# A change to a kernel

A Trainium2 kernel in raw Bass. Each change is traced through the code before it is run; then its result is given, and at the end why.

## The inputs

From the reference program:

~~~python
kernel_name = 'mk_gnn_preln_d4_gnn_r8_d6eeb2'
~~~

The reference program's inputs, by name, type and shape:

~~~text
x: float32 [1250, 512]
src: int32 [21250]
dst: int32 [21250]
edge_attr_128: float32 [21250, 128]
edge_weight: float32 [21250]
edge_weight1: float32 [21250, 1]
L0_gnn_W_self: float32 [512, 512]
L0_gnn_W_neigh: float32 [512, 512]
L0_gnn_bias: float32 [512]
L0_gnn_gamma: float32 [512]
L0_gnn_beta: float32 [512]
L1_gnn_W1: float32 [512, 256]
L1_gnn_b1: float32 [256]
L1_gnn_W2: float32 [256, 512]
L1_gnn_b2: float32 [512]
L2_gnn_W1: float32 [512, 640]
L2_gnn_b1: float32 [512]
L2_gnn_W2: float32 [512, 512]
L2_gnn_b2: float32 [512]
L2_gnn_W_ih: float32 [1536, 512]
L2_gnn_W_hh: float32 [1536, 512]
L2_gnn_b_ih: float32 [1536]
L2_gnn_b_hh: float32 [1536]
L2_gnn_gamma: float32 [512]
L2_gnn_beta: float32 [512]
L2_gnn_run_mean: float32 [512]
L2_gnn_run_var: float32 [512]
L3_gnn_W: float32 [512, 512]
L3_gnn_b: float32 [512]
~~~

## The kernel

This version passes the check below. Parts that the changes do not touch are left out, as marked.

~~~python
from contextlib import ExitStack
import numpy as np
import concourse.bass as bass
from concourse import mybir
F32 = mybir.dt.float32
I32 = mybir.dt.int32
F32R = mybir.dt.float32r
BF16 = mybir.dt.bfloat16
ALU = mybir.AluOpType
ACT = mybir.ActivationFunctionType
AX_X = mybir.AxisListType.X
P = 128
N = 1250
E = 21250
# ... lines 15 to 17 left out
NT = -(-N // P)
# ... lines 19 to 22 left out
COL = 8
USED = JV + 1
J = -(-USED // COL) * COL
PAIR = 2 * P
CELLS = NT * NT
CELL_CHUNKS = (E + CELLS * (P - 1)) // P
CELL_CHUNKS += CELL_CHUNKS % 2
DST_PAIRS = -(-((E + NT * (PAIR - 1)) // PAIR) // 4) * 4
DST_CHUNKS = 2 * DST_PAIRS
AW = CELLS * P
SPARE = 2
SPAN = 512 // (CELLS + 1)
SPANS = -(-J // SPAN)
# ... lines 36 to 41 left out
WIDE = 2 * GROUP
WHOLE = 3
# ... lines 44 to 55 left out
def build_gnn(nc, x_in, src_in, dst_in, attr_in, w_in, w1_in, w_self, w_neigh, b0, gamma0, beta0,
# ... lines 57 to 70 left out
    ys_dram = nc.dram_tensor("ys", (P, NT * D), F32, kind="Internal").ap()
    adj3_dram = nc.dram_tensor("adj3", (P, AW), F32, kind="Internal").ap()
    w1e_dram = nc.dram_tensor("wt_w1e", (P, D), F32, kind="Internal").ap()
    with ExitStack() as ctx:
        def sb(name, shape, dt=F32):
            return ctx.enter_context(nc.sbuf_tensor(name, shape, dt))
        def sem(name):
            return ctx.enter_context(nc.semaphore(name))
# ... lines 79 to 95 left out
        arena = sb("arena", [P, 2 * AW + 3 * NT * D])
# ... lines 97 to 111 left out
        idx2 = sb("idx2", [P, J], I32)
        pay2 = sb("pay2", [P, J, 2])
        ident = sb("ident", [P, P])
# ... lines 115 to 129 left out
        gidx = sb("gidx", [P, 2 * SPAN], I32)
        cring = tiles[:, 3, 0:2 * SPAN * 4].rearrange("p (a c w) -> p a c w", a=2, c=SPAN)
        pb = [ctx.enter_context(nc.psum_tensor(f"pb{n}", [P, 512], F32)) for n in range(8)]
        adj3 = adj.rearrange("p (m c d) -> p m c d", m=2, c=CELLS)
# ... lines 134 to 142 stand in the diff
            a = adj[:, scur[0]:scur[0] + words]
            scur[0] += words
            return a if dt is F32 else a.bitcast(dt)
        oh1 = sort_part(B1 * SPAN * SPANS // 2, BF16).rearrange("p (j b) -> p j b", j=SPAN * SPANS)
        sums1 = sort_part(B1 * SPANS // 2, BF16).rearrange("p (g b) -> p g b", g=SPANS)
        more1 = sort_part(B1 * SPAN // 2 + 1, BF16)[:, 0:B1 * SPAN].rearrange("p (g b) -> p g b", g=SPAN)
        picked = sort_part(2 * SPAN * B1).rearrange("p (a j b) -> p a j b", a=2, j=SPAN)
        row_of = sort_part(SPANS * P // 2, BF16).rearrange("p (g m) -> p g m", g=SPANS)
        later = sort_part((P + SPANS) // 2 + 1, BF16)
        below = sort_part(P // 2, BF16)
        base_b = sort_part(B1 // 2, BF16)
        oh = sort_part(B2 * J // 2, BF16).rearrange("p (b j) -> p b j", b=B2)
        cs = sort_part(B2 * J // 2, BF16).rearrange("p (b j) -> p b j", b=B2)
        sel = sort_part(B2 * J)
# ... lines 157 to 160 left out
        def temp(words, dt=F32):
            a = xf[:, cursor[0]:cursor[0] + words]
            cursor[0] += words
            return a if dt is F32 else a.bitcast(dt)
        srci, dsti = temp(J, I32), temp(J, I32)
        t_i = temp(J, I32)
        t_j = temp(J, I32)
        st_f, dt_f = temp(J), temp(J)
# ... lines 169 to 180 stand in the diff
        ptot = temp(B2)
        pcum = temp(B2)
        before = temp(B1)
        base_i = temp(B1, I32)
        base_t = temp(B1, I32)
        cnts = temp(B1)
        cnti = temp(B1, I32)
        nsup = temp(B1)
        endp = temp(B1)
        offs = temp(B1)
        pidx = temp(3)
        cmp_t = temp(B1)
# ... lines 193 to 207 left out
        early = adj[:, 0:6 * D].rearrange("p (b f) -> p b f", b=6)
# ... lines 209 to 258 left out
        cell_zeros = (CELL_CHUNKS + SPARE) * 4 // CELL_ZEROS
        dst_zeros = (DST_CHUNKS + SPARE) * EW // DST_ZEROS
        assert max(cell_zeros, dst_zeros) <= COL * EW
        assert cell_zeros * CELL_ZEROS == (CELL_CHUNKS + SPARE) * 4 and dst_zeros * DST_ZEROS == (DST_CHUNKS + SPARE) * EW
# ... lines 263 to 266 left out
                    [ws_high[:, 1, k] for k in range(KT)],
                    [low[:, k * D:(k + 1) * D] for k in range(KT)],
                    [low[:, KT * D:(KT + 1) * D], spare_high[:, 8], ering_high[:, 0], ering_high[:, 1]]]
        loaded = sem("loaded")
# ... lines 271 to 282 stand in the diff
        wt_stored = [sem(f"wt_stored{k}") for k in range(2)]
        vec_loaded = sem("vec_loaded")
        const_ready = sem("const_ready")
        zero_ready = sem("zero_ready")
# ... lines 287 to 290 left out
        order_ready = [sem(f"order_ready{k}") for k in range(2)]
# ... lines 292 to 297 left out
        for_dve, dve_read = sem("for_dve"), sem("dve_read")
# ... lines 299 to 360 left out
        h1_jobs = ["deg0", "deg1", ("h1T", 0)]
        for t in range(NT):
            h1_jobs += ([("h1T", t + 1)] if t + 1 < NT else []) + [("g1", t)]
        act_jobs += h1_jobs + [("a1T", t) for t in range(NT)]
# ... lines 365 to 371 stand in the diff
                order += ([(a, t + 2)] if t + 2 < NT else []) + [(y, t)]
            return order
        dve_jobs += [("y0", t) for t in range(NT)]
        dve_jobs += [("x1", t) for t in range(NT)] + sums_then("a1", "y1")
        dve_jobs += [("p2", t) for t in range(NT)]
        for t in range(NT):
            dve_jobs += [("hn", t), ("r", t), ("z", t), ("in", t)]
        dve_jobs += sums_then("agg3", "y3")
        V = numbered(dve_jobs)
# ... lines 381 to 396 left out
        def dve_bank(job):
            return pb[4 + V[job] % 4]
# ... lines 399 to 409 left out
        def _(sp):
# ... lines 411 to 413 left out
            sp.wait_ge(const_ready, 1)
# ... lines 415 to 440 left out
            for k, v in enumerate((b0, gamma0, beta0)):
                sp.dma_start(vec[:, k], v.rearrange("(a f) -> a f", a=1).to_broadcast([P, D])).then_inc(vec_loaded, 16)
# ... lines 443 to 451 left out
            for t in range(1, NT + 2):
# ... lines 453 to 455 left out
                if t >= 2:
                    sp.wait_ge(dve_read, V[("ys", t - 2)] + 1)
                    sp.dma_start(ys_dram[:, (t - 2) * D:(t - 1) * D], ye[:, t % 2]).then_inc(ye_stored[t % 2], 16)
            sp.wait_ge(c_scattered[0], 16 * SPAN * (SPANS // 2))
            sp.wait_ge(c_scattered[1], 16 * (USED - SPAN * (SPANS // 2)))
            sp.dma_start(free[:, 0:CELL_CHUNKS * 4],
                         cell_rows.rearrange("(p c) w -> p (c w)", p=P)[:, 0:CELL_CHUNKS * 4]).then_inc(cells_loaded, 16)
# ... lines 463 to 467 left out
            sp.wait_ge(for_dve, V[("ys", NT - 1)] + 1)
# ... lines 469 to 471 left out
            sp.wait_ge(dve_read, V[("ys", NT - 1)] + 1)
# ... lines 473 to 488 left out
            sp.wait_ge(block_added, CELL_CHUNKS)
# ... lines 490 to 513 left out
            sp.wait_ge(for_dve, V[("a1", NT - 1)] + 1)
            sp.dma_start(b1_v, b1_2.rearrange("(a f) -> a f", a=1).to_broadcast([P, D])).then_inc(b1_loaded, 16)
            for v, row in ((bx_v, b_ih[0:D]), (by_v, b_ih[D:2 * D]), (bz_v, b_ih[2 * D:3 * D]),
                           (bw_v, b_hh[2 * D:3 * D]), (sc_v, gamma2), (sh_v, beta2)):
                sp.dma_start(v, row.rearrange("(a f) -> a f", a=1).to_broadcast([P, D])).then_inc(vec2_loaded, 16)
            sp.dma_start(mean_v, mean2.rearrange("(a f) -> a f", a=1).to_broadcast([P, D])).then_inc(vec2_loaded, 16)
# ... lines 520 to 523 left out
            sp.dma_start(var_v, var2.rearrange("(a f) -> a f", a=1).to_broadcast([P, D])).then_inc(vec2_loaded, 16)
            sp.dma_start(vec[:, 0], b_hh[0:D].rearrange("(a f) -> a f", a=1).to_broadcast([P, D])).then_inc(vec2_loaded, 16)
            sp.dma_start(vec[:, 1], b_hh[D:2 * D].rearrange("(a f) -> a f", a=1).to_broadcast([P, D])).then_inc(vec2_loaded, 16)
            edge_t = dst_rows.rearrange("(p c) w -> p c w", p=P)
            def rows_turn(i, n=WIDE, between=None):
                for q in range(n // 4):
                    at_least(sp, turned, WIDE * i + 4 * q - 12)
                    sp.sem_inc(rows_passed, 1)
                    at_least(sp, msg_added, WIDE * i + 4 * q - 12)
                    sp.sem_inc(rows_passed, 1)
                    at_least(sp, hot_ready, WIDE * i + 4 * q - 12)
                    sp.sem_inc(rows_passed, 1)
# ... lines 536 to 538 left out
            for t in range(NT):
# ... lines 540 to 543 left out
                sp.wait_ge(dve_read, V[("p2", t)] + 1)
# ... lines 545 to 549 left out
            whole = DST_CHUNKS // WIDE
# ... lines 551 to 557 left out
            sp.dma_start(vec[:, 2], b_3.rearrange("(a f) -> a f", a=1).to_broadcast([P, D])).then_inc(vec_loaded, 16)
            sp.wait_ge(for_dve, V[("hn", NT - 1)] + 1)
# ... lines 560 to 574 left out
        def _(pool):
            def passed():
                pool.sem_inc(pool_passed, 1)
            nc.gpsimd.memset(srci, 0)
            nc.gpsimd.memset(dsti, NT * P)
            nc.gpsimd.memset(wt_t, 0.0)
            nc.gpsimd.memset(w1t_t, 0.0).then_inc(const_ready, 1)
            nc.gpsimd.iota(iob_f, [[1, J]], base=0, channel_multiplier=0,
                           allow_small_or_imprecise_dtypes=True)
            nc.gpsimd.iota(pidx, [[P, 3]], base=0, channel_multiplier=1,
                           allow_small_or_imprecise_dtypes=True).then_inc(iota_ready, 1)
            nc.gpsimd.memset(ident[:], 1.0).then_inc(const_ready, 1)
            nc.gpsimd.memset(tri, 1.0).then_inc(const_ready, 1)
            pool.wait_ge(const_ready, 3)
            nc.gpsimd.affine_select(out=ident[:], in_=ident[:], compare_op=ALU.is_equal, fill=0.0, base=0,
                                    pattern=[[1, P]], channel_multiplier=-1).then_inc(const_ready, 1)
            nc.gpsimd.affine_select(out=tri, in_=tri, compare_op=ALU.is_gt, fill=0.0, base=0,
                                    pattern=[[1, P]], channel_multiplier=-1).then_inc(const_ready, 1)
            nc.gpsimd.iota(iota1[:], [[1, P]], base=1, channel_multiplier=0,
                           allow_small_or_imprecise_dtypes=True).then_inc(const_ready, 1)
            nc.gpsimd.memset(onesq, 1.0)
            nc.gpsimd.memset(apart, 1.0)
# ... lines 597 to 606 stand in the diff
            for d in range(1, SPAN):
                nc.gpsimd.tensor_tensor(apart[:, d - 1, :, d:], cell5[:, :, d:], cell5[:, :, 0:SPAN - d],
                                        ALU.subtract).then_inc(own_apart, 1)
            pool.wait_ge(own_equal, 2)
            same = apart.rearrange("p d g j -> p d (g j)")
            nc.gpsimd.tensor_tensor(own, same[:, 0], same[:, 1], ALU.add).then_inc(own_ready, 1)
# ... lines 613 to 619 left out
            def index_span(i, a, n=SPAN):
                at_least(pool, c_scattered[a], 16 * SPAN * i)
                passed()
                c = bass.ds(SPAN * (2 * i + a), n)
                nc.gpsimd.tensor_copy(cring[:, a, 0:n], pay1[:, c, :])
                nc.gpsimd.tensor_copy(gidx[:, SPAN * a:SPAN * a + n], idx1[:, c]).then_inc(cells_indexed, 1)
            def scatter_span(i, a, prepare_next, n=SPAN):
                pool.wait_ge(cells_indexed, 2 * i + a + 1)
                passed()
                for k in range(n):
                    nc.gpsimd.indirect_dma_start(cell_rows[:, :], bass.IndirectOffsetOnAxis(gidx[:, SPAN * a + k:SPAN * a + k + 1], 0),
# ... lines 631 to 634 left out
            for n in range(2):
                pool.wait_ge(order_ready[0], n + 1)
# ... lines 637 to 639 left out
            for n in range(2, len(BATCHES) - 1):
                first, last = BATCHES[n] // 2, BATCHES[n + 1] // 2 - 1
                final = n == len(BATCHES) - 2
                pool.wait_ge(order_ready[0], n + 1)
# ... lines 644 to 651 left out
            pool.wait_ge(order_ready[1], 1)
# ... lines 653 to 656 left out
            def prepare_edges(i, q):
# ... lines 658 to 661 left out
                nc.gpsimd.tensor_copy(gidx[:, 4 * q:4 * q + 4], idx2[:, c]).then_inc(edges_indexed, 1)
            def edges_there(i, q, last=False):
                pool.wait_ge(e_loaded[q], 16 * i + (32 if last and q else 16))
# ... lines 665 to 672 left out
            def weights_turn(i, with_column=None, chunks=TURN):
                for q in range(chunks // 2):
                    pool.wait_ge(dst_hot, TURN // 2 * i + q + 1)
                    hot = ohd(2 * q, 2)
                    nc.gpsimd.tensor_tensor(hot[:, :, 1:3], hot[:, :, 0:1].to_broadcast([P, 2, 2, P]),
                                            cellm[:, bass.ds(TURN * i + 2 * q, 2), 2:4].unsqueeze(3).to_broadcast([P, 2, 2, P]),
                                            ALU.mult).then_inc(weighted, 1)
# ... lines 680 to 723 left out
        def _(act):
# ... lines 725 to 734 left out
            act.wait_ge(own_apart, SPAN - 1)
# ... lines 736 to 778 left out
            for t in range(NT):
                if t >= 2:
                    act.wait_ge(for_dve, V[("ys", t - 2)] + 1)
# ... lines 782 to 805 left out
            for t in range(NT):
# ... lines 807 to 822 left out
                if t == 2 * KT:
                    act.wait_ge(for_dve, V[("y0", NT - 1)] + 1)
# ... lines 825 to 827 left out
            act.wait_ge(for_dve, V[("y0", NT - 1)] + 1)
# ... lines 829 to 832 left out
            nc.scalar.dma_start(vec[:, 1], b2_1.rearrange("(a f) -> a f", a=1).to_broadcast([P, D])).then_inc(vec_loaded, 16)
# ... lines 834 to 837 left out
            nc.scalar.dma_start(vec[:, 0, 0:DH], b1_1.rearrange("(a f) -> a f", a=1).to_broadcast([P, DH])).then_inc(vec_loaded, 16)
            def turned1(t):
                if t >= 2:
                    act.wait_ge(for_dve, V[("y1", t - 2)] + 1)
# ... lines 842 to 845 left out
            def h2_turned(t):
                act.wait_ge(for_dve, V[("p2", t - 2)] + 1)
                copy_job(("h2T", t), flat(h2T_high[:, t % 2]))
            turned1(0)
            for t in range(NT):
                if t + 1 < NT:
                    turned1(t + 1)
                if t == NT - 2:
                    act.wait_ge(for_dve, V[("a1", NT - 1)] + 1)
# ... lines 855 to 895 left out
            def high_of_turned(kind, t):
                if t:
                    act.wait_ge(for_dve, V[("hn" if kind == "hgT" else "in", t - 1)] + 1)
# ... lines 899 to 903 left out
            def high_matrix(t):
                act.wait_ge(adj3_loaded[t % 2], 16 * (t // 2 + 1))
                if t >= 2:
                    act.wait_ge(for_dve, V[("agg3", t - 2)] + 1)
# ... lines 908 to 912 left out
            act.wait_ge(summed, DST_CHUNKS)
# ... lines 914 to 918 left out
            for t in range(NT):
# ... lines 920 to 926 left out
                if t == NT - 1:
                    act.wait_ge(for_dve, V[("z", t)] + 1)
# ... lines 929 to 933 left out
                if t == NT - 1:
                    act.wait_ge(for_dve, V[("in", t)] + 1)
# ... lines 936 to 941 left out
            def turned3(t):
                if t >= 2:
                    act.wait_ge(for_dve, V[("y3", t - 2)] + 1)
# ... lines 945 to 954 left out
        def _(pe):
# ... lines 956 to 958 left out
            def to_dve(job):
                at_least(pe, dve_read, V[job] - 3)
                return dve_bank(job)
# ... lines 962 to 967 left out
            def sort_products(job, cols):
                b = to_dve(job)
                nc.tensor.matmul(b[:, 0:cols], tri, ptot[:, 0:cols], start=True, stop=True)
                nc.tensor.matmul(b[:, 128:128 + cols], onesq, ptot[:, 0:cols], start=True, stop=True).then_inc(for_dve, 1)
            def linear(job, parts, wide):
                b, done = (to_dve(job), for_dve) if job in V else (to_act(job), for_act)
# ... lines 974 to 980 left out
            def turn_weights(n):
                pe.wait_ge(raw_loaded[n % 2], 16 * (n // 2 + 1))
                for k in range(5 if n == 0 else KT):
                    b = to_act(("w", n, k))
                    f = (k * P) % 640
                    for o in range(KT):
                        ins = nc.tensor.transpose(b[:, o * P:(o + 1) * P], wst[:, n % 2, o, f:f + P], ident[:])
                    ins.then_inc(for_act, 1)
            def columns(g):
# ... lines 990 to 1001 stand in the diff
                pe.wait_ge(sums1_ready, n + 1)
                nc.tensor.matmul(b[:, 0:(last - first) * B1], below, sums1[:, first:last].rearrange("p g b -> p (g b)"),
                                 start=True, stop=False)
                for g in range(first, last):
# ... lines 1006 to 1037 stand in the diff
            def fold(gate, products):
                for k in products:
                    job = ("m", gate, k) if k < KT else ("c", gate)
                    b = to_act(job)
                    for o in range(KT):
                        left = w2_raw[:, o, k * P:(k + 1) * P] if k < KT else b2_wide[:, o]
                        ins = nc.tensor.matmul(b[:], left, ih_turned[:, gate, o], start=o == 0, stop=o == KT - 1)
                    ins.then_inc(for_act, 1)
# ... lines 1046 to 1053 stand in the diff
            pe.wait_ge(totals_ready, 1)
            sort_products("prefix2", B2)
            fold(2, range(2, KT + 1))
            pe.wait_ge(sorted_all, 1)
            b = to_dve("tables")
            nc.tensor.matmul(b[0:1, 0:P], tabf[:, 0:1], ident[:], start=True, stop=True)
            nc.tensor.matmul(b[0:1, P:2 * P], tabf[:, 1:2], ident[:], start=True, stop=True)
            nc.tensor.matmul(b[0:1, 2 * P:3 * P], tabf[:, 2:3], ident[:], start=True, stop=True)
            nc.tensor.matmul(b[0:1, 3 * P:4 * P], tabf[:, 3:4], ident[:], start=True, stop=True).then_inc(for_dve, 1)
            def build_blocks():
                def turn(i, chunks=TURN):
                    for k in range(chunks):
# ... lines 1066 to 1072 left out
                with pe.Fori(1, CELL_CHUNKS // TURN) as i:
# ... lines 1074 to 1087 left out
            def sum_neighbours(job, blocks_of, rows_of, wide):
# ... lines 1089 to 1092 left out
                ins.then_inc(for_dve, 1)
            def sum0(t, tiles_of):
# ... lines 1095 to 1098 left out
                if tiles_of[-1] == NT - 1:
                    ins.then_inc(for_dve, 1)
# ... lines 1101 to 1106 left out
            pe.wait_ge(block_added, CELL_CHUNKS)
# ... lines 1108 to 1140 left out
            def turn1(t):
                pe.wait_ge(dve_read, V[("a1", t)] + 1)
# ... lines 1143 to 1156 left out
            def linear_parts(job, left_high, left_low, right_high, right_low):
# ... lines 1158 to 1162 left out
                ins.then_inc(for_dve, 1)
# ... lines 1164 to 1170 left out
            pe.wait_ge(dve_read, V[("p2", NT - 1)] + 1)
            def t_edges(i, k):
# ... lines 1173 to 1175 left out
                nc.tensor.transpose(pb[k % 2][:, 0:P], edge_rows(k)[:, 0, 0:DE], ident[:]).then_inc(turned, 1)
# ... lines 1177 to 1181 left out
            def s_edges(i, k):
                c = WIDE * i + k
                whole = k % 4 == WHOLE
# ... lines 1185 to 1230 left out
            def three_products(t, job, parts, b, first, last):
# ... lines 1232 to 1239 left out
                if last:
                    ins.then_inc(for_dve, 1)
# ... lines 1242 to 1253 left out
            def sum_rows3(t, rows_of, first, last):
# ... lines 1255 to 1263 left out
                if last:
                    ins.then_inc(for_dve, 1)
            def sum_neighbours3(t):
                sum_rows3(t, FIRST_ROWS + [NT - 1], True, True)
            def turn3(t):
                pe.wait_ge(dve_read, V[("agg3", t)] + 1)
# ... lines 1270 to 1285 left out
        def _(dve):
            chain = [0]
            def link(ins):
                chain[0] += 1
                ins.then_inc(step, 1)
                dve.wait_ge(step, chain[0])
# ... lines 1292 to 1314 stand in the diff
                first, last = SUMMED[n], SUMMED[n + 1]
                hot5 = oh1[:, SPAN * first:SPAN * last].rearrange("p (g j) b -> p g j b", j=SPAN)
                total, more = sums1[:, first:last], more1[:, 0:last - first]
                vtt(total, hot5[:, :, 0], hot5[:, :, 1], ALU.add)
                if n:
                    dve.wait_ge(sums1_ready, n)
# ... lines 1321 to 1351 stand in the diff
                first, last = SUMMED[n], SUMMED[n + 1]
                b = dve_bank(("slot", n))
                dve.wait_ge(for_dve, V[("slot", n)] + 1)
                for span in range(first, last):
                    k = min(SPAN, J - SPAN * span)
                    ins = vtt(picked[:, span % 2, 0:k],
                              b[:, (span - first) * B1:(span - first + 1) * B1].unsqueeze(1).to_broadcast([P, k, B1]),
                              oh1[:, SPAN * span:SPAN * span + k], ALU.mult)
                    if span < last - 1:
                        link(ins)
                    else:
                        ins.then_inc(dve_read, 1)
                        dve.wait_ge(dve_read, V[("slot", n)] + 1)
# ... lines 1365 to 1372 stand in the diff
                    dve.wait_ge(own_ready, 3)
                link(vtt(t_i[:, c], sum_a[:, c], own[:, c], ALU.add))
                link(vts(t_j[:, c], t_i[:, c], 7, None, ALU.arith_shift_right))
                link(vts(t_i[:, c], t_i[:, c], P - 1, None, ALU.bitwise_and))
                link(nc.vector.tensor_copy(sum_a[:, c], t_i[:, c]))
                link(nc.vector.tensor_copy(sum_b[:, c], t_j[:, c]))
# ... lines 1379 to 1387 stand in the diff
                link(vts(cmp_t[:, 0:CELLS], endp[:, 0:CELLS], pidx[:, col:col + 1], None, ALU.is_le))
                link(nc.vector.tensor_reduce(tabf[:, col:col + 1], cmp_t[:, 0:CELLS], AX_X, ALU.add))
# ... lines 1390 to 1399 stand in the diff
                link(nc.vector.tensor_copy(pcum[:, 0:buckets], csb[:, :, J - 1]))
                nc.vector.tensor_copy(ptot[:, 0:1], pcum[:, 0:1])
                vtt(ptot[:, 1:buckets], pcum[:, 1:buckets], pcum[:, 0:buckets - 1],
                    ALU.subtract).then_inc(totals_ready, 1)
                b = dve_bank(job)
                dve.wait_ge(for_dve, V[job] + 1)
                link(vts(cnts[:, 0:buckets], b[:, 128:128 + buckets], float(unit - 1), None, ALU.add))
                link(nc.vector.tensor_copy(cnti[:, 0:buckets], cnts[:, 0:buckets]))
                link(vts(cnti[:, 0:buckets], cnti[:, 0:buckets], unit.bit_length() - 1, None, ALU.arith_shift_right))
                link(nc.vector.tensor_copy(nsup[:, 0:buckets], cnti[:, 0:buckets]))
                link(nc.vector.tensor_tensor_scan(endp[:, 0:buckets], nsup[:, 0:buckets], nsup[:, 0:buckets], 0.0,
                                                  ALU.add, ALU.max))
                link(vtt(offs[:, 0:buckets], endp[:, 0:buckets], nsup[:, 0:buckets], ALU.subtract))
                link(vts(offs[:, 0:buckets], offs[:, 0:buckets], float(unit), None, ALU.mult))
                link(nc.vector.memset(offs[:, buckets - 1:buckets], float(chunks * P)))
                link(vtt(offs[:, 0:buckets], offs[:, 0:buckets], b[:, 0:buckets], ALU.add))
                link(vtt(offs[:, 0:buckets], offs[:, 0:buckets], pcum[:, 0:buckets], ALU.subtract))
                link(vtt(offs[:, 0:buckets], offs[:, 0:buckets], ptot[:, 0:buckets], ALU.add))
                ins = vts(offs[:, 0:buckets], offs[:, 0:buckets], -1.0, None, ALU.add)
                ins.then_inc(dve_read, 1)
                dve.wait_ge(dve_read, V[job] + 1)
                for lo in range(0, J, width):
                    c = slice(lo, lo + width)
                    part = sel[:, 0:buckets * width].rearrange("p (b j) -> p b j", b=buckets)
                    for q in range(buckets):
                        ins = vstt(part[:, q], csb[:, q, c], offs[:, q:q + 1], ohb[:, q, c], ALU.add, ALU.mult)
                    link(ins)
                    link(nc.vector.tensor_reduce(sum_a[:, c], part.rearrange("p b j -> p j b"), AX_X, ALU.add))
                    link(nc.vector.tensor_copy(t_i[:, c], sum_a[:, c]))
                    link(vts(t_j[:, c], t_i[:, c], 7, None, ALU.arith_shift_right))
                    link(vts(t_i[:, c], t_i[:, c], P - 1, None, ALU.bitwise_and))
                    link(nc.vector.tensor_copy(sum_a[:, c], t_i[:, c]))
                    link(nc.vector.tensor_copy(sum_b[:, c], t_j[:, c]))
                    link(vstt(sum_a[:, c], sum_a[:, c], float(chunks + SPARE), sum_b[:, c], ALU.mult, ALU.add))
                    nc.vector.tensor_copy(idx[:, c], sum_a[:, c]).then_inc(ready, 1)
# ... lines 1435 to 1441 stand in the diff
            half = (6 * D + 2 * AW) // 2
            nc.vector.memset(adj[:, 6 * D:half], 0.0)
            def inverse_root(job, ap, square):
# ... lines 1445 to 1447 left out
            def layernorm(job, dst, src):
# ... lines 1449 to 1451 left out
                link(vts(dst, src, one_mv[:, 0:1], one_rstd[:], ALU.subtract, ALU.mult))
            def read(job, emit):
                dve.wait_ge(for_dve, V[job] + 1)
                emit(dve_bank(job)).then_inc(dve_read, 1)
                dve.wait_ge(dve_read, V[job] + 1)
# ... lines 1457 to 1474 left out
            dve.wait_ge(for_dve, V["tables"] + 1)
# ... lines 1476 to 1485 left out
            nc.vector.tensor_copy(dst_at, b[0:1, 3 * P:3 * P + DST_PAIRS]).then_inc(dve_read, 1)
            dve.wait_ge(dve_read, V["tables"] + 1)
# ... lines 1488 to 1508 left out
            def hot(i, k):
                vtt(ohd(k % TURN, 2)[:, :, 0], counting.unsqueeze(1).to_broadcast([P, 2, P]),
                    cellm[:, bass.ds(PLACED * i + k, 2), 1:2].to_broadcast([P, 2, P]), ALU.is_equal).then_inc(dst_hot, 1)
# ... lines 1512 to 1516 left out
            def add_block(i, k, at):
# ... lines 1518 to 1522 left out
                vtt(front, sums[:, :, 0:HALF], front, ALU.add).then_inc(front_added, 1)
                at_least(dve, block_added, n)
                vtt(back, sums[:, :, HALF:], back, ALU.add).then_inc(block_added, 1)
# ... lines 1526 to 1553 left out
            dve.wait_ge(front_added, CELL_CHUNKS)
            dve.wait_ge(block_added, CELL_CHUNKS)
            def degree(m, group):
                for s in range(1, NT):
                    for n, part in enumerate(group):
                        blocks_of = adj3[:, m, part.start * NT:part.stop * NT].rearrange("p (t s) d -> p t s d", s=NT)
                        total = deg_parts[:, m, part]
# ... lines 1561 to 1568 left out
            dve.sem_inc(deg_ready, 1)
# ... lines 1570 to 1572 left out
            dve.sem_inc(deg_ready, 1)
# ... lines 1574 to 1576 left out
            for t in range(NT):
# ... lines 1578 to 1589 left out
                vstt(xs[:, t], y, one_rstd[:], xs[:, t], ALU.mult, ALU.add).then_inc(step, 1)
                dve.wait_ge(step, chain[0])
                dve.sem_inc(y_used, 1)
# ... lines 1593 to 1595 left out
                vts(mv[:, t, 0:1], mv[:, t, 0:1], rstd[:, t:t + 1], -1.0, ALU.mult, ALU.mult).then_inc(norm_ready, 1)
                if t == DINV_AFTER:
# ... lines 1598 to 1602 left out
                    dve.sem_inc(dinv_ready, 1)
            dve.wait_ge(vec_loaded, 80)
            for t in range(NT):
# ... lines 1606 to 1608 left out
                vts(x, x, 0.0, dinv[:, t:t + 1], ALU.max, ALU.mult).then_inc(x1_ready, 1)
# ... lines 1610 to 1614 left out
            for k in range(KT):
                dve.wait_ge(p_high, k + 1)
                vtt(w1h_low[:, k], ws[:, 0, k], w1h_high[:, k].bitcast(F32), ALU.subtract).then_inc(p_low, 1)
            def low_h2(t):
                dve.wait_ge(act_read, A[("h2T", t)] + 1)
                vtt(h2T_low[:, t % 2], act_bank(("h2T", t))[:].rearrange("p (k n) -> p k n", k=KT),
                    h2T_high[:, t % 2].bitcast(F32), ALU.subtract).then_inc(p_low, 1)
# ... lines 1622 to 1657 left out
            dve.sem_inc(vec_folded, 1)
# ... lines 1659 to 1664 left out
            def low(i, k):
# ... lines 1666 to 1668 left out
                vstt(low_part[:, k % 4], rows[:, k % GROUP], 0.0, high[:, k % 4].bitcast(F32), ALU.max, ALU.subtract).then_inc(msg_ready, 1)
# ... lines 1670 to 1676 left out
            def turn(i, n, first, last):
                pairs = WIDE // 2
# ... lines 1679 to 1695 left out
            def low_of_turned(kind, t):
                n = 0 if kind == "hgT" else 1
                dve.wait_ge(part_high, 2 * t + n + 1)
                vtt(high[:, 2 * n + 1], part_bank(kind, t)[:], high[:, 2 * n].bitcast(F32), ALU.subtract).then_inc(part_low, 1)
            def low_of_weights(b):
                for k in range(KT):
                    dve.wait_ge(weight_high, KT * b + k + 1)
                    vtt(gru_low[b][:, k], gru_w[:, b, k], gru_high[b][k].bitcast(F32), ALU.subtract).then_inc(weight_low, 1)
# ... lines 1704 to 1708 left out
            def low_matrix(t):
                dve.wait_ge(high3, PARTS3[("matrix", t)] + 1)
                vtt(a3[:, t % 2, 1], adj_part3[:, t % 2], a3[:, t % 2, 0].bitcast(F32), ALU.subtract).then_inc(low3, 1)
            def low_rows(k):
                dve.wait_ge(high3, PARTS3[("row", k)] + 1)
                vtt(h3[:, 1, k], h[:, k], h3[:, 0, k].bitcast(F32), ALU.subtract).then_inc(low3, 1)
# ... lines 1715 to 1761 left out
            def low_agg(t):
                dve.wait_ge(act_read, A[("agg3T", t)] + 1)
                vtt(agg_low[:, t % 2], act_bank(("agg3T", t))[:].rearrange("p (k n) -> p k n", k=KT),
                    hT_high[:, t % 2].bitcast(F32), ALU.subtract).then_inc(agg_low_ready, 1)
            sum3(0)
            low_matrix(2)
            for k in range(KT):
                dve.wait_ge(w3_high, k + 1)
                vtt(ws_high[:, 0, k], ws[:, 0, k], ws_high[:, 1, k].bitcast(F32), ALU.subtract).then_inc(w3_low, 1)
# ... lines 1771 to 1800 left out
~~~

## The check

Each version is built for the chip and then run in the instruction-level simulator with its race detector on. The run must end, and the outputs must be finite and agree with the reference within bounds. A version can fail by a data race, a semaphore race, a deadlock, NaN or inf, wrong values, a read of memory that it has not written, or a refusal by the build. The simulator fills memory that was never written with NaN and refuses most reads of bytes that still belong to an earlier tile.

## Change 1, to the kernel above

~~~diff
--- before.py
+++ after.py
@@ -134,9 +134,11 @@
         wst = g[:, 0:2 * KT * 640].rearrange("p (b k f) -> p b k f", b=2, k=KT)
         B1 = CELLS + 2
         B2 = NT + 1
-        O_PARTS = [0, 9, 18, 26, 31, SPANS]
-        BATCHES = [0, 1, 2, 4, 8, 14, 24, SPANS]
-        SUMMED = [0, 1, 2, 4, 8, 11, 14, 19, 24, 29, SPANS]
+        SIDE = P // NT
+        FIRST_SPANS = 4
+        O_PARTS = [0, FIRST_SPANS, 12, 20, 28, SPANS]
+        BATCHES = [0, 1, 2, FIRST_SPANS, 6, 10, 16, 24, SPANS]
+        SUMMED = [0, 1, 2, FIRST_SPANS, 6, 10, 13, 16, 20, 24, 29, SPANS]
         HALF = P // 2
         scur = [0]
         def sort_part(words, dt=F32):
@@ -169,12 +171,13 @@
         cell_f = temp(SPAN * SPANS)
         own, own_rest = temp(SPAN * SPANS), temp(SPAN * SPANS)
         apart = temp(4 * SPAN * SPANS).rearrange("p (d g j) -> p d g j", d=4, g=SPANS)
-        last_row = temp(P)
+        same_place, same_tile = temp(SIDE), temp(NT)
+        kept = temp(NT * SIDE).rearrange("p (s j) -> p s j", s=NT)
+        by_row = temp(NT)
+        by_cell = temp(CELLS).rearrange("p (d s) -> p d s", d=NT)
         row_p = temp(1)
-        dt_b = temp(J // 2).bitcast(BF16)
         wt_t, w1t_t = temp(J), temp(J)
         sum_a, sum_b = temp(J), temp(J)
-        iob = temp(52).bitcast(BF16)
         iob_f = temp(J)
         tri = temp(P)
         onesq = temp(P)
@@ -271,12 +274,11 @@
         ends_loaded = sem("ends_loaded")
         edges_loaded = sem("edges_loaded")
         iota_ready = sem("iota_ready")
-        sort_const = sem("sort_const")
         hot1_ready = sem("hot1_ready")
         sums1_ready = sem("sums1_ready")
         cells_known, own_apart, own_equal, own_ready = sem("cells_known"), sem("own_apart"), sem("own_equal"), sem("own_ready")
         row_known, row_ready = sem("row_known"), sem("row_ready")
-        counts_summed = sem("counts_summed")
+        tiles_hot, counts_summed = sem("tiles_hot"), sem("counts_summed")
         weights_copied = sem("weights_copied")
         base_ready = sem("base_ready")
         raw_loaded = [sem(f"raw_loaded{k}") for k in range(2)]
@@ -365,7 +367,9 @@
         act_jobs += [("h2T", t) for t in range(NT)]
         act_jobs += [("agg3T", t) for t in range(NT)]
         A = numbered(act_jobs)
-        dve_jobs = ["before", "total"] + [("slot", n) for n in range(len(SUMMED) - 1)] + ["prefix2", "tables"] + [("ys", t) for t in range(NT)]
+        early_slots = SUMMED.index(FIRST_SPANS)
+        dve_jobs = ["pairs", "early", "total"] + [("slot", n) for n in range(early_slots)] + ["before"]
+        dve_jobs += [("slot", n) for n in range(early_slots, len(SUMMED) - 1)] + ["prefix2", "tables"] + [("ys", t) for t in range(NT)]
         def sums_then(a, y):
             order = [(a, 0), (a, 1)]
             for t in range(NT):
@@ -597,10 +601,6 @@
             nc.gpsimd.memset(base_b, 0.0)
             nc.gpsimd.memset(cell_f[:, J:], 0.0)
             nc.gpsimd.memset(oh1[:, J:].rearrange("p j b -> p (j b)"), 0.0)
-            nc.gpsimd.memset(last_row, 1.0).then_inc(const_ready, 1)
-            pool.wait_ge(const_ready, 7)
-            nc.gpsimd.affine_select(out=last_row, in_=last_row, compare_op=ALU.is_equal, fill=0.0, base=-(P - 1),
-                                    pattern=[[0, P]], channel_multiplier=1).then_inc(const_ready, 1)
             nc.gpsimd.memset(ones[:], 1.0).then_inc(const_ready, 1)
             cell5 = cell_f.rearrange("p (g j) -> p g j", j=SPAN)
             pool.wait_ge(cells_known, 1)
@@ -990,12 +990,23 @@
                 return min(SPAN, J - SPAN * g)
             def hot_span(g, n):
                 return oh1[:, SPAN * g:SPAN * g + n].rearrange("p j b -> p (j b)")
-            def count_span(g):
-                n = columns(g) * B1
-                ins = nc.tensor.matmul(dve_bank("before")[:, 0:n], later[:, SPANS - 1 - g:SPANS - 1 - g + P],
-                                       hot_span(g, columns(g)), start=g == 0, stop=g == SPANS - 1)
-                if g == SPANS - 1:
-                    ins.then_inc(for_dve, 1)
+            def count_pairs():
+                groups = J // SIDE
+                b = to_dve("pairs")
+                pe.wait_ge(tiles_hot, 2)
+                dst_hots, src_hots = (a[:, 0:NT].rearrange("p b (k q) -> p q (b k)", q=groups) for a in (oh, cs))
+                for q in range(groups):
+                    ins = nc.tensor.matmul(b[0:NT * SIDE, 0:NT * SIDE], dst_hots[:, q], src_hots[:, q],
+                                           start=q == 0, stop=q == groups - 1)
+                ins.then_inc(for_dve, 1)
+            def count_spans(job, spans, last):
+                b = to_dve(job)
+                for g in spans:
+                    n = columns(g) * B1
+                    ins = nc.tensor.matmul(b[:, 0:n], later[:, SPANS - 1 - g:SPANS - 1 - g + P],
+                                           hot_span(g, columns(g)), start=g == 0, stop=g == last)
+                    if g == last:
+                        ins.then_inc(for_dve, 1)
             def rank_spans(n):
                 b = to_dve(("slot", n))
                 first, last = SUMMED[n], SUMMED[n + 1]
@@ -1006,32 +1017,36 @@
                     ins = nc.tensor.matmul(b[:, (g - first) * B1:(g - first + 1) * B1], row_of[:, g], base_b,
                                            start=False, stop=g == last - 1)
                 ins.then_inc(for_dve, 1)
-            pe.wait_ge(const_ready, 9)
-            turn_weights(0)
-            pe.wait_ge(sort_const, 1)
-            for q in range(len(O_PARTS) - 1):
-                pe.wait_ge(hot1_ready, q + 1)
-                for g in range(O_PARTS[q], O_PARTS[q + 1]):
-                    count_span(g)
+            pe.wait_ge(const_ready, 8)
+            count_pairs()
+            pe.wait_ge(hot1_ready, 1)
+            count_spans("early", range(FIRST_SPANS - 1), FIRST_SPANS - 2)
             pe.wait_ge(counts_summed, 1)
-            nc.tensor.matmul(dve_bank("total")[:, 0:B1], last_row, before, start=True, stop=True).then_inc(for_dve, 1)
+            nc.tensor.matmul(to_dve("total")[:, 0:CELLS], onesq[0:NT * SIDE], by_cell[0:NT * SIDE].rearrange("p d s -> p (d s)"),
+                             start=True, stop=True).then_inc(for_dve, 1)
             pe.wait_ge(base_ready, 2)
             pe.wait_ge(row_ready, 2)
             rank_spans(0)
+            rank_spans(1)
+            turn_weights(0)
+            rank_spans(2)
             turn_weights(1)
-            rank_spans(1)
-            rank_spans(2)
+            for q in range(1, len(O_PARTS) - 1):
+                pe.wait_ge(hot1_ready, q + 1)
+                count_spans("before", range(O_PARTS[q] if q > 1 else 0, O_PARTS[q + 1]), SPANS - 1)
+                if q == 1:
+                    turn_weights(2)
+            pe.wait_ge(base_ready, 4)
             rank_spans(3)
-            turn_weights(2)
+            turn_weights(3)
             rank_spans(4)
-            turn_weights(3)
             turn_weights(4)
             rank_spans(5)
             turn_weights(5)
             rank_spans(6)
             turn_weights(6)
+            rank_spans(7)
             turn_weights(7)
-            rank_spans(7)
             turn_weights(8)
             rank_spans(8)
             turn_weights(9)
@@ -1046,8 +1061,9 @@
             pe.wait_ge(w2_loaded, 16)
             pe.wait_ge(b2_ready, 1)
             pe.wait_ge(act_read, wj[7])
+            rank_spans(9)
             fold(0, range(0, 2))
-            rank_spans(9)
+            rank_spans(10)
             fold(0, range(2, 5))
             fold(1, range(KT + 1))
             fold(2, range(0, 2))
@@ -1292,23 +1308,32 @@
             vts, vtt, vstt = nc.vector.tensor_scalar, nc.vector.tensor_tensor, nc.vector.scalar_tensor_tensor
             nc.vector.memset(zeros, 0.0).then_inc(zero_ready, 1)
             dve.wait_ge(iota_ready, 1)
-            nc.vector.tensor_copy(iob, iob_f[:, 0:104])
             vts(below, iob_f[:, 0:P], pidx[:, 0:1], None, ALU.is_gt)
             vts(later[:, 0:SPANS + P], iob_f[:, 0:SPANS + P], float(SPANS), None, ALU.is_ge)
             link(vts(row_p, pidx[:, 0:1], float(HALF), float(-HALF), ALU.is_ge, ALU.mult))
             vstt(row_p, row_p, -1.0, pidx[:, 0:1], ALU.mult, ALU.subtract).then_inc(row_known, 1)
+            dve.wait_ge(const_ready, 4)
+            nc.vector.memset(offs[:, CELLS:B1], float(CELL_CHUNKS))
+            grid = ident[0:NT * SIDE, 0:NT * SIDE].rearrange("p (d j) -> p d j", d=NT)
+            nc.vector.tensor_reduce(same_place[0:NT * SIDE], grid.rearrange("p d j -> p j d"), AX_X, ALU.add)
+            nc.vector.tensor_reduce(same_tile[0:NT * SIDE], grid, AX_X, ALU.add)
             dve.wait_ge(ends_loaded, 16 * 4)
             vts(t_i, srci, 7, None, ALU.arith_shift_right)
             link(vts(t_j, dsti, 7, None, ALU.arith_shift_right))
             nc.vector.tensor_copy(st_f, t_i)
             link(nc.vector.tensor_copy(dt_f, t_j))
-            link(vstt(cell_f[:, 0:J], dt_f, float(NT), st_f, ALU.mult, ALU.add))
-            dve.sem_inc(cells_known, 1)
-            dve.sem_inc(sort_const, 1)
-            for q in range(len(O_PARTS) - 1):
-                for j in range(SPAN * O_PARTS[q], min(SPAN * O_PARTS[q + 1], J)):
-                    ins = vts(oh1[:, j], iob[:, 0:B1], cell_f[:, j:j + 1], None, ALU.is_equal)
-                ins.then_inc(hot1_ready, 1)
+            vstt(cell_f[:, 0:J], dt_f, float(NT), st_f, ALU.mult, ALU.add).then_inc(cells_known, 1)
+            vtt(oh, iob_f[:, 0:B2].unsqueeze(2).to_broadcast([P, B2, J]),
+                dt_f.unsqueeze(1).to_broadcast([P, B2, J]), ALU.is_equal).then_inc(tiles_hot, 1)
+            vtt(cs[:, 0:NT], iob_f[:, 0:NT].unsqueeze(2).to_broadcast([P, NT, J]),
+                st_f.unsqueeze(1).to_broadcast([P, NT, J]), ALU.is_equal).then_inc(tiles_hot, 1)
+            def hot_part(q):
+                c = slice(SPAN * O_PARTS[q], min(SPAN * O_PARTS[q + 1], J))
+                n = c.stop - c.start
+                vtt(oh1[:, c], iob_f[:, 0:B1].unsqueeze(1).to_broadcast([P, n, B1]),
+                    cell_f[:, c].unsqueeze(2).to_broadcast([P, n, B1]), ALU.is_equal).then_inc(hot1_ready, 1)
+            dve.wait_ge(cells_known, 1)
+            hot_part(0)
             def whole(b):
                 return b[:, 0:SPAN * B1].rearrange("p (j b) -> p b j", j=SPAN)
             def sum_spans(n):
@@ -1321,31 +1346,40 @@
                 link(vtt(more, hot5[:, :, 2], hot5[:, :, 3], ALU.add))
                 link(vtt(total, total, hot5[:, :, 4], ALU.add))
                 vtt(total, total, more, ALU.add).then_inc(sums1_ready, 1)
-            dve.wait_ge(const_ready, 9)
+            def sum_before(job):
+                dve.wait_ge(for_dve, V[job] + 1)
+                nc.vector.tensor_reduce(before, whole(dve_bank(job)), AX_X, ALU.add).then_inc(dve_read, 1)
+                dve.wait_ge(dve_read, V[job] + 1)
+            def base_rows():
+                link(vstt(base_i, offs, float(P), before, ALU.mult, ALU.add))
+                vts(base_t, base_i, 255, None, ALU.bitwise_and)
+                link(vts(base_i, base_i, 65280, None, ALU.bitwise_and))
+                nc.vector.tensor_copy(base_b[HALF:HALF + SPANS], base_t[0:SPANS]).then_inc(base_ready, 1)
+                nc.vector.tensor_copy(base_b[0:SPANS], base_i[0:SPANS]).then_inc(base_ready, 1)
+            both = slice(0, NT * SIDE)
+            dve.wait_ge(for_dve, V["pairs"] + 1)
+            vtt(kept[both], dve_bank("pairs")[both, 0:NT * SIDE].rearrange("p (s j) -> p s j", s=NT),
+                same_place[both].unsqueeze(1).to_broadcast([NT * SIDE, NT, SIDE]), ALU.mult).then_inc(dve_read, 1)
+            dve.wait_ge(dve_read, V["pairs"] + 1)
+            link(nc.vector.tensor_reduce(by_row[both], kept[both], AX_X, ALU.add))
+            vtt(by_cell[both], same_tile[both].unsqueeze(2).to_broadcast([NT * SIDE, NT, NT]),
+                by_row[both].unsqueeze(1).to_broadcast([NT * SIDE, NT, NT]), ALU.mult).then_inc(counts_summed, 1)
+            sum_before("early")
             dve.wait_ge(hot1_ready, 1)
             sum_spans(0)
-            nc.vector.tensor_copy(dt_b, dt_f)
+            dve.wait_ge(for_dve, V["total"] + 1)
+            vts(cnti[:, 0:CELLS], dve_bank("total")[:, 0:CELLS], float(P - 1), None, ALU.add).then_inc(dve_read, 1)
+            dve.wait_ge(dve_read, V["total"] + 1)
+            link(vts(cnti[:, 0:CELLS], cnti[:, 0:CELLS], 7, None, ALU.arith_shift_right))
+            link(nc.vector.tensor_copy(nsup[:, 0:CELLS], cnti[:, 0:CELLS]))
+            link(nc.vector.tensor_tensor_scan(endp[:, 0:CELLS], nsup[:, 0:CELLS], nsup[:, 0:CELLS], 0.0, ALU.add, ALU.max))
+            link(vtt(offs[:, 0:CELLS], endp[:, 0:CELLS], nsup[:, 0:CELLS], ALU.subtract))
+            base_rows()
             vts(t_i, srci, P - 1, None, ALU.bitwise_and)
-            link(vts(t_j, dsti, P - 1, None, ALU.bitwise_and))
-            dve.wait_ge(for_dve, V["before"] + 1)
-            nc.vector.tensor_reduce(before, whole(dve_bank("before")), AX_X, ALU.add).then_inc(dve_read, 1)
-            dve.wait_ge(dve_read, V["before"] + 1)
-            dve.sem_inc(counts_summed, 1)
+            vts(t_j, dsti, P - 1, None, ALU.bitwise_and)
+            sum_spans(1)
             nc.vector.tensor_copy(st_f, t_i)
             link(nc.vector.tensor_copy(dt_f, t_j))
-            dve.wait_ge(for_dve, V["total"] + 1)
-            vts(cnti, dve_bank("total")[:, 0:B1], float(P - 1), None, ALU.add).then_inc(dve_read, 1)
-            dve.wait_ge(dve_read, V["total"] + 1)
-            link(vts(cnti, cnti, 7, None, ALU.arith_shift_right))
-            link(nc.vector.tensor_copy(nsup, cnti))
-            link(nc.vector.tensor_tensor_scan(endp, nsup, nsup, 0.0, ALU.add, ALU.max))
-            link(vtt(offs, endp, nsup, ALU.subtract))
-            link(nc.vector.memset(offs[:, CELLS:CELLS + 1], float(CELL_CHUNKS)))
-            link(vstt(base_i, offs, float(P), before, ALU.mult, ALU.add))
-            vts(base_t, base_i, 255, None, ALU.bitwise_and)
-            link(vts(base_i, base_i, 65280, None, ALU.bitwise_and))
-            nc.vector.tensor_copy(base_b[HALF:HALF + SPANS], base_t[0:SPANS]).then_inc(base_ready, 1)
-            nc.vector.tensor_copy(base_b[0:SPANS], base_i[0:SPANS]).then_inc(base_ready, 1)
             vts(pay1[:, :, 0], st_f, 1.0, -1.0, ALU.add, ALU.mult)
             link(vts(pay1[:, :, 1], dt_f, 1.0, None, ALU.add))
             def pick_spans(n):
@@ -1365,8 +1399,15 @@
                     link(nc.vector.tensor_reduce(sum_a[:, SPAN * span:SPAN * span + k], picked[:, span % 2, 0:k], AX_X, ALU.add))
             for n in range(len(BATCHES) - 1):
                 c = slice(SPAN * BATCHES[n], min(SPAN * BATCHES[n + 1], J))
+                if BATCHES[n] == FIRST_SPANS:
+                    for q in range(1, len(O_PARTS) - 1):
+                        hot_part(q)
+                    dve.wait_ge(hot1_ready, len(O_PARTS) - 1)
+                    sum_spans(early_slots)
+                    sum_before("before")
+                    base_rows()
                 for m in range(SUMMED.index(BATCHES[n]), SUMMED.index(BATCHES[n + 1])):
-                    if 2 <= m < len(SUMMED) - 2:
+                    if early_slots <= m < len(SUMMED) - 2:
                         sum_spans(m + 1)
                     pick_spans(m)
                 if n == 0:
@@ -1379,9 +1420,8 @@
                 link(vstt(sum_a[:, c], sum_a[:, c], float(CELL_CHUNKS + SPARE), sum_b[:, c], ALU.mult, ALU.add))
                 nc.vector.tensor_copy(idx1[:, c], sum_a[:, c]).then_inc(order_ready[0], 1)
                 if n == 0:
-                    sum_spans(1)
                     sum_spans(2)
-                if n == 3:
+                if n == 4:
                     dve.wait_ge(b2_loaded, 16 * KT)
                     nc.vector.tensor_copy(b2_wide, b2_col.unsqueeze(2).to_broadcast([P, KT, P])).then_inc(b2_ready, 1)
             for col in range(3):
@@ -1390,10 +1430,8 @@
             link(vts(tabf[:, 0:3], tabf[:, 0:3], float(CELLS - 1), float(P), ALU.min, ALU.mult))
             nc.vector.tensor_copy(pay2[:].bitcast(I32)[:, :, 0], srci)
             link(vts(pay2[:, :, 1], dt_f, 1.0, -1.0, ALU.add, ALU.mult))
-            def places(buckets, bucket_of, chunks, unit, job, idx, tab_cols, width, ready):
+            def places(buckets, chunks, unit, job, idx, tab_cols, width, ready):
                 ohb, csb = oh[:, 0:buckets], cs[:, 0:buckets]
-                link(vtt(ohb, iob[:, 0:buckets].unsqueeze(2).to_broadcast([P, buckets, J]),
-                         bucket_of.unsqueeze(1).to_broadcast([P, buckets, J]), ALU.is_equal))
                 flat_oh = ohb.rearrange("p b j -> p (b j)")
                 flat_cs = csb.rearrange("p b j -> p (b j)")
                 link(nc.vector.tensor_tensor_scan(flat_cs, flat_oh, flat_oh, 0.0, ALU.add, ALU.max))
@@ -1435,7 +1473,7 @@
                 for n, col in enumerate(tab_cols):
                     link(vts(cmp_t[:, 0:buckets - 1], endp[:, 0:buckets - 1], pidx[:, n:n + 1], None, ALU.is_le))
                     link(nc.vector.tensor_reduce(tabf[:, col:col + 1], cmp_t[:, 0:buckets - 1], AX_X, ALU.add))
-            places(B2, dt_b, DST_CHUNKS, PAIR, "prefix2", idx2, [3], J, order_ready[1])
+            places(B2, DST_CHUNKS, PAIR, "prefix2", idx2, [3], J, order_ready[1])
             vts(tabf[:, 3:4], tabf[:, 3:4], float(NT - 1), float(D), ALU.min, ALU.mult).then_inc(sorted_all, 1)
             nc.vector.memset(xs[:, NT - 1], 0.0).then_inc(x_free, 1)
             dve.wait_ge(for_act, A[("c", 2)] + 1)
~~~

### Trace

1. Hunks in order.
 - Constants: `SIDE`, `FIRST_SPANS`, new `O_PARTS`, `BATCHES`, `SUMMED`.
 - Temps: `last_row`, `dt_b`, `iob` go; `same_place`, `same_tile`, `kept`, `by_row`, `by_cell` come.
 - Semaphores: `sort_const` goes, `tiles_hot` comes.
 - `dve_jobs`: "pairs" and "early" are new and "before" moves, so the `pb[4 + V % 4]` banks shift.
 - Pool: two `last_row` instructions and a wait go.
 - PE: `count_pairs`, `count_spans`, a new job order, and `const_ready` 9 becomes 8.
 - `rank_spans(9)` moves and `rank_spans(10)` is added.
 - DVE prologue: `const_ready` 4, early `oh` and `cs`, `hot_part`.
 - DVE totals: `sum_before`, `base_rows`, pair counting; the `const_ready` 9 wait goes.
 - Batch loop: a second base at `FIRST_SPANS`; `b2_wide` at `n == 4`.
 - `places` loses `bucket_of`.

2. Numbers. N = 1250 gives NT = 10 and CELLS = 100. SPAN = 512 // 101 = 5, B1 = 102, B2 = 11. The definition of `JV` is left out; E // P = 166 would give USED = 167, J = 168, SPANS = 34. Then SIDE = 12, NT * SIDE = 120, groups = 14. Temps fall from 128 + 84 + 52 = 264 words to 12 + 10 + 120 + 10 + 100 = 252, so space closes.

3. Is the pair view legal? `"p b (k q) -> p q (b k)"` with q = 14 gives k = 12. The step of b is 168 = 12 * 14, so b and k merge into one step of 14. Each operand is [128, 120] and the output 120 by 120 fp32 is 480 bytes per partition, inside one bank. 168 = 12 * 14 leaves no remainder. The view closes.

4. Are the counts right? Row (d, k) times column (s, j) is kept where k = j, since `same_place` sums the identity over d. `by_row` sums over j; `by_cell` spreads by `same_tile`; the `onesq` product sums the 120 rows. That yields the count of cell d * 10 + s on every partition. Padding has `dsti` = 1280, tile 10, outside `oh[:, 0:NT]`, while `offs[:, CELLS:B1]` supplies the padding base. The arithmetic closes.

5. Can the second `base_rows()` overwrite `base_b` while PE still reads it? Slots 0, 1, 2 cover spans 0 to 3. `pick_spans` for each waits `for_dve` at V[slot] + 1, which is incremented by the last matmul reading `base_b`. The second base comes after those, and PE waits `base_ready` 4 before `rank_spans(3)`. Closed.

6. Does "early" cover what slots 0 to 2 need? It sums `range(3)`, starting at g = 0 and stopping at g = 2. By `later`'s shift, the row of span r receives spans before r, so rows 0 to 3 need spans 0 to 2. `O_PARTS[1]` = 4, so `hot1_ready` 1 covers them. For "before", q = 1 counts from 0 to 11 and q = 4 ends at 33, the stop. Both runs close.

7. DVE's new wait is `dve.wait_ge(const_ready, 4)`, before `ident` is reduced. Pool's increments are: `w1t_t` memset 1, `ident` memset 2, `tri` memset 3; then `pool.wait_ge(const_ready, 3)`; `ident` select 4. So 4 is reached and means the identity is there. Closed.

8. PE's wait is `pe.wait_ge(const_ready, 8)`, ahead of `count_pairs()`. Are 8 increments still made? Continuing: `tri` select 5, `iota1` 6. Before the change: `last_row` memset 7, agreeing with the removed `pool.wait_ge(const_ready, 7)`; `last_row` select 8; `ones` memset 9, agreeing with both old waits for 9. Both removed instructions carried `.then_inc(const_ready, 1)`. After the change `ones` brings the semaphore to 7.

9. Could another printed line give the eighth? `sp.wait_ge(const_ready, 1)` only waits. `onesq`, `apart`, `base_b`, `cell_f` and `oh1` memsets carry no increment. No DVE or PE line increments it. Pool's stretch from its first memset to the `own_ready` line is printed whole. Pool's lines 613 to 619 and ACT's opening are left out, so an increment there is not excluded by sight; but the old waits 7 and 9 match the visible count exactly, so none is indicated. The printed total is 7 and the threshold is 8.

10. Follow it. PE stops before its first new matmul. `for_dve` is not raised for "pairs", and DVE, after `hot_part(0)`, stops at `dve.wait_ge(for_dve, V["pairs"] + 1)`. `counts_summed`, `base_ready` and `order_ready` then never move, so Pool stops at `pool.wait_ge(order_ready[0], n + 1)`. SP's scatter wait has no supplier either. Nothing in that chain can raise `const_ready`, so the run cannot end.

11. Is something met earlier? DVE's early `oh` and `cs` writes go to their own `sort_part` ranges; `dt_f` and `st_f` are linked before use; `cell_f` is ordered for `hot_part` by `cells_known`, and Pool only reads it from there. Pool's memset covers `oh1[:, J:]`, while `hot_part(0)` writes columns 0 to 19. The `same_place`, `same_tile` and `offs` writes touch separate temps. No earlier fault appears.

12. Weighing: the layout and counting logic close. The `const_ready` threshold is one above what the remaining printed increments reach, and it stops PE on every schedule. The forecast is a hang, with some doubt left for the unprinted lines.

Verdict before the run: it deadlocks (chance of passing: 10 in 100).

### Result

The version failed with a data race.

~~~text
RaceCondition: Single-core race (core 0)
READ(arena) without proper synchronization with prior op WRITE(arena) which is Pool instruction #20, but this READ is only synchronized with Pool instructions through #14.
Prior Instruction I-529 :  PL Memset out=[dt.float32@arena_set+26776:[[40960, 128], [1, 2]]] mode=Const constant=0 
Current Instruction I-533 :  PL TensorTensor wait:S[cells_known]>=1 out=[dt.float32@arena_set+27119:[[40960, 128], [5, 34], [1, 4]]] in=[dt.float32@arena_set+26609:[[40960, 128], [5, 34], [1, 4]], dt.float32@arena_set+26608:[[40960, 128], [5, 34], [1, 4]]] op=AluOpType.subtract  update:S[own_apart]++1
~~~

## Trying a fix

Pool's first `own_apart` subtraction (I-533) reads the last two words of `cell_f`, zeroed by Pool instruction #20, `memset(cell_f[:, J:], 0.0)` (I-529). Its `cells_known` wait orders it only after Pool's #14, the `ident` select: DVE passes `const_ready` 4 before raising `cells_known`. The removed `pool.wait_ge(const_ready, 7)`, fed by the `last_row` memset behind those memsets, had ordered them; program order alone does not. The removed `last_row` memset and `affine_select` leave seven `const_ready` increments for PE's `wait_ge(const_ready, 8)`, the shortfall in step 8. A repair must supply something that orders Pool's subtraction after the memsets, such as a Pool wait or an explicit drain behind them, and an eighth increment. Counting the `oh1` memset as seventh gives both, restores the old wait, also orders the `apart` memset, and leaves `ones` as eighth.

~~~diff
--- before.py
+++ after.py
@@ -601,5 +601,6 @@
             nc.gpsimd.memset(base_b, 0.0)
             nc.gpsimd.memset(cell_f[:, J:], 0.0)
-            nc.gpsimd.memset(oh1[:, J:].rearrange("p j b -> p (j b)"), 0.0)
+            nc.gpsimd.memset(oh1[:, J:].rearrange("p j b -> p (j b)"), 0.0).then_inc(const_ready, 1)
+            pool.wait_ge(const_ready, 7)
             nc.gpsimd.memset(ones[:], 1.0).then_inc(const_ready, 1)
             cell5 = cell_f.rearrange("p (g j) -> p g j", j=SPAN)
~~~

The seventh increment follows the `cell_f` memset in Pool's queue, so the restored wait orders the subtraction after it. `ones` then makes eight and PE can start `count_pairs`; through PE, DVE's first `base_b` write also follows Pool's memset. All increments come from Pool in order, so no new semaphore race is apparent. Left-out waits and faults hidden behind the early stop in the reordered PE and DVE jobs remain the risk, but the printed bank order closes. Chance of passing: 83 in 100.

The patched version passed the check.

The run confirms that the race is gone and that the whole patched version ends with values within bounds; it was not run on a chip. The patch cures the fault and keeps the change; the `ones` memset and the Pool instructions behind it now wait for the `oh1` memset. No run had a Pool wait that ends the race while PE was left one increment short, so PE's shortfall stays a count. The try's "must supply" is too strict about the eighth increment: by the printed lines, a wait for 7 after `ones`, with PE's threshold at 7, should serve too, provided that no left-out line waits for 8. That form was not run.

## Why change 1 failed

The deciding rule comes from the message: to the race detector, Pool program order alone does not order a Pool read after an earlier Pool write. Before the change the wait for 7 did. By the Trainium skill's GPSIMD page each core works through instructions in turn, so the memsets before the counted one are done too.

Chip harm by this pair is not settled: both operands start at partition 0, so each core reads its own writes, whereas the page's warning concerns a different core.

The trace in hindsight. Step 11 went wrong in its close, "No earlier fault appears". Its remark on `cell_f`, "Pool only reads it from there", holds after `cells_known` but passes over an earlier Pool write of the tail that `cell5` reads. Step 8 quoted the removed `pool.wait_ge(const_ready, 7)` only to count increments. It never asked which earlier Pool writes that wait covered. Listing the Pool memsets before the wait against the operands after it would have shown the pair.

Steps 8 to 10 recount correctly: the printed increments reach 7 and PE waits for 8. That hang is a likely second fault, not run by itself, because the race comes first: `cells_known` needs nothing from PE. The patched version does not have it, since the `oh1` increment brings the total to 8. Step 12 therefore ranked a later fault first.

To carry over. When a change removes a semaphore wait from Pool's queue, list every earlier Pool write that the wait covered and find what now orders each later Pool access to those bytes, besides recounting the semaphore.
